# Embedding-gather flow control: completion semaphores of the row gathers and the waits that pace their issue

A Trainium2 kernel in raw Bass, reviewed for correctness before it was run.

## The reference

~~~python
import numpy as np
import jax
import jax.numpy as jnp
def _softmax(x, axis=-1):
    return jax.nn.softmax(x, axis=axis)
def _gelu(x):
    return jax.nn.gelu(x, approximate=True)
def _silu(x):
    return jax.nn.silu(x)
def _sigmoid(x):
    return jax.nn.sigmoid(x)
def _layernorm(x, axis=-1, eps=1e-05):
    m = jnp.mean(x, axis=axis, keepdims=True)
    v = jnp.var(x, axis=axis, keepdims=True)
    return (x - m) / jnp.sqrt(v + eps)
def _scatter_add(tgt, idx, src, axis=0):
    return tgt.at[idx].add(src)
def _segment_sum(src, seg, n):
    return jax.ops.segment_sum(src, seg, n)
kernel_name = 'mk_dlrm_tower_d1_rec_r8_0105bd'
def setup_inputs(seed: int=0):
    np.random.seed(seed)
    _w = jnp.asarray
    def _rec_inputs():
        import jax
        import jax.numpy as jnp
        _tk = jax.random.key(seed)
        dense_ctx = jax.random.normal(jax.random.fold_in(_tk, 190), (2048, 16), jnp.float32)
        ids = jnp.stack([jax.random.randint(jax.random.fold_in(_tk, 200 + f), (2048,), 0, v, jnp.int32) for f, v in enumerate([1000, 1250, 1000, 12500, 1000, 125000, 12500, 1000, 1000, 12500, 12500, 1000, 125000, 1000, 125000, 1250, 125000, 1250, 1000, 1250, 1000, 125000, 125000, 1000, 12500, 125000, 1000, 12500, 1250, 12500, 1250, 1000, 1000, 1000, 1000, 1250, 1000, 1250, 1000, 1250])], axis=1)
        tbl_0 = 0.05 * jax.random.normal(jax.random.fold_in(_tk, 500 + 0), (1000, 32), jnp.float32)
        tbl_1 = 0.05 * jax.random.normal(jax.random.fold_in(_tk, 500 + 1), (1250, 32), jnp.float32)
        tbl_2 = 0.05 * jax.random.normal(jax.random.fold_in(_tk, 500 + 2), (1000, 32), jnp.float32)
        tbl_3 = 0.05 * jax.random.normal(jax.random.fold_in(_tk, 500 + 3), (12500, 32), jnp.float32)
        tbl_4 = 0.05 * jax.random.normal(jax.random.fold_in(_tk, 500 + 4), (1000, 32), jnp.float32)
        tbl_5 = 0.05 * jax.random.normal(jax.random.fold_in(_tk, 500 + 5), (125000, 32), jnp.float32)
        tbl_6 = 0.05 * jax.random.normal(jax.random.fold_in(_tk, 500 + 6), (12500, 32), jnp.float32)
        tbl_7 = 0.05 * jax.random.normal(jax.random.fold_in(_tk, 500 + 7), (1000, 32), jnp.float32)
        tbl_8 = 0.05 * jax.random.normal(jax.random.fold_in(_tk, 500 + 8), (1000, 32), jnp.float32)
        tbl_9 = 0.05 * jax.random.normal(jax.random.fold_in(_tk, 500 + 9), (12500, 32), jnp.float32)
        tbl_10 = 0.05 * jax.random.normal(jax.random.fold_in(_tk, 500 + 10), (12500, 32), jnp.float32)
        tbl_11 = 0.05 * jax.random.normal(jax.random.fold_in(_tk, 500 + 11), (1000, 32), jnp.float32)
        tbl_12 = 0.05 * jax.random.normal(jax.random.fold_in(_tk, 500 + 12), (125000, 32), jnp.float32)
        tbl_13 = 0.05 * jax.random.normal(jax.random.fold_in(_tk, 500 + 13), (1000, 32), jnp.float32)
        tbl_14 = 0.05 * jax.random.normal(jax.random.fold_in(_tk, 500 + 14), (125000, 32), jnp.float32)
        tbl_15 = 0.05 * jax.random.normal(jax.random.fold_in(_tk, 500 + 15), (1250, 32), jnp.float32)
        tbl_16 = 0.05 * jax.random.normal(jax.random.fold_in(_tk, 500 + 16), (125000, 32), jnp.float32)
        tbl_17 = 0.05 * jax.random.normal(jax.random.fold_in(_tk, 500 + 17), (1250, 32), jnp.float32)
        tbl_18 = 0.05 * jax.random.normal(jax.random.fold_in(_tk, 500 + 18), (1000, 32), jnp.float32)
        tbl_19 = 0.05 * jax.random.normal(jax.random.fold_in(_tk, 500 + 19), (1250, 32), jnp.float32)
        tbl_20 = 0.05 * jax.random.normal(jax.random.fold_in(_tk, 500 + 20), (1000, 32), jnp.float32)
        tbl_21 = 0.05 * jax.random.normal(jax.random.fold_in(_tk, 500 + 21), (125000, 32), jnp.float32)
        tbl_22 = 0.05 * jax.random.normal(jax.random.fold_in(_tk, 500 + 22), (125000, 32), jnp.float32)
        tbl_23 = 0.05 * jax.random.normal(jax.random.fold_in(_tk, 500 + 23), (1000, 32), jnp.float32)
        tbl_24 = 0.05 * jax.random.normal(jax.random.fold_in(_tk, 500 + 24), (12500, 32), jnp.float32)
        tbl_25 = 0.05 * jax.random.normal(jax.random.fold_in(_tk, 500 + 25), (125000, 32), jnp.float32)
        tbl_26 = 0.05 * jax.random.normal(jax.random.fold_in(_tk, 500 + 26), (1000, 32), jnp.float32)
        tbl_27 = 0.05 * jax.random.normal(jax.random.fold_in(_tk, 500 + 27), (12500, 32), jnp.float32)
        tbl_28 = 0.05 * jax.random.normal(jax.random.fold_in(_tk, 500 + 28), (1250, 32), jnp.float32)
        tbl_29 = 0.05 * jax.random.normal(jax.random.fold_in(_tk, 500 + 29), (12500, 32), jnp.float32)
        tbl_30 = 0.05 * jax.random.normal(jax.random.fold_in(_tk, 500 + 30), (1250, 32), jnp.float32)
        tbl_31 = 0.05 * jax.random.normal(jax.random.fold_in(_tk, 500 + 31), (1000, 32), jnp.float32)
        tbl_32 = 0.05 * jax.random.normal(jax.random.fold_in(_tk, 500 + 32), (1000, 32), jnp.float32)
        tbl_33 = 0.05 * jax.random.normal(jax.random.fold_in(_tk, 500 + 33), (1000, 32), jnp.float32)
        tbl_34 = 0.05 * jax.random.normal(jax.random.fold_in(_tk, 500 + 34), (1000, 32), jnp.float32)
        tbl_35 = 0.05 * jax.random.normal(jax.random.fold_in(_tk, 500 + 35), (1250, 32), jnp.float32)
        tbl_36 = 0.05 * jax.random.normal(jax.random.fold_in(_tk, 500 + 36), (1000, 32), jnp.float32)
        tbl_37 = 0.05 * jax.random.normal(jax.random.fold_in(_tk, 500 + 37), (1250, 32), jnp.float32)
        tbl_38 = 0.05 * jax.random.normal(jax.random.fold_in(_tk, 500 + 38), (1000, 32), jnp.float32)
        tbl_39 = 0.05 * jax.random.normal(jax.random.fold_in(_tk, 500 + 39), (1250, 32), jnp.float32)
        _rk = jax.random.fold_in(_tk, 7)
        W_top1 = 0.0354441 * jax.random.normal(jax.random.fold_in(_tk, 801), (796, 512), jnp.float32)
        W_top2 = 0.0441942 * jax.random.normal(jax.random.fold_in(_tk, 802), (512, 256), jnp.float32)
        W_top3 = 0.0625 * jax.random.normal(jax.random.fold_in(_tk, 803), (256, 1), jnp.float32)
        b_top1 = jnp.zeros((512,), jnp.float32)
        b_top2 = jnp.zeros((256,), jnp.float32)
        return (dense_ctx, ids, tbl_0, tbl_1, tbl_2, tbl_3, tbl_4, tbl_5, tbl_6, tbl_7, tbl_8, tbl_9, tbl_10, tbl_11, tbl_12, tbl_13, tbl_14, tbl_15, tbl_16, tbl_17, tbl_18, tbl_19, tbl_20, tbl_21, tbl_22, tbl_23, tbl_24, tbl_25, tbl_26, tbl_27, tbl_28, tbl_29, tbl_30, tbl_31, tbl_32, tbl_33, tbl_34, tbl_35, tbl_36, tbl_37, tbl_38, tbl_39, W_top1, b_top1, W_top2, b_top2, W_top3)
    dense_ctx, ids, tbl_0, tbl_1, tbl_2, tbl_3, tbl_4, tbl_5, tbl_6, tbl_7, tbl_8, tbl_9, tbl_10, tbl_11, tbl_12, tbl_13, tbl_14, tbl_15, tbl_16, tbl_17, tbl_18, tbl_19, tbl_20, tbl_21, tbl_22, tbl_23, tbl_24, tbl_25, tbl_26, tbl_27, tbl_28, tbl_29, tbl_30, tbl_31, tbl_32, tbl_33, tbl_34, tbl_35, tbl_36, tbl_37, tbl_38, tbl_39, W_top1, b_top1, W_top2, b_top2, W_top3 = _rec_inputs()
    def _L0_rec_setup():
        import jax, jax.numpy as jnp
        import numpy as np
        NUM_FIELDS = 40
        _I_IDX, _J_IDX = np.triu_indices(NUM_FIELDS, k=1)
        key = jax.random.key(seed)
        k1, k2 = jax.random.split(key)
        batch, num_fields, embed_dim = (1024, NUM_FIELDS, 32)
        num_interactions = num_fields * (num_fields - 1) // 2
        embeddings = jax.random.normal(k1, (batch, num_fields, embed_dim), dtype=jnp.float32)
        W = jax.random.normal(k2, (num_interactions, embed_dim, embed_dim), dtype=jnp.float32)
        return {'embeddings': embeddings, 'W': W}
    _L0_rec_all = _L0_rec_setup()
    _L0_rec_in = {k: v for k, v in _L0_rec_all.items() if k in ('W',)}
    del _L0_rec_all
    return {'dense_ctx': dense_ctx, 'ids': ids, 'tbl_0': tbl_0, 'tbl_1': tbl_1, 'tbl_2': tbl_2, 'tbl_3': tbl_3, 'tbl_4': tbl_4, 'tbl_5': tbl_5, 'tbl_6': tbl_6, 'tbl_7': tbl_7, 'tbl_8': tbl_8, 'tbl_9': tbl_9, 'tbl_10': tbl_10, 'tbl_11': tbl_11, 'tbl_12': tbl_12, 'tbl_13': tbl_13, 'tbl_14': tbl_14, 'tbl_15': tbl_15, 'tbl_16': tbl_16, 'tbl_17': tbl_17, 'tbl_18': tbl_18, 'tbl_19': tbl_19, 'tbl_20': tbl_20, 'tbl_21': tbl_21, 'tbl_22': tbl_22, 'tbl_23': tbl_23, 'tbl_24': tbl_24, 'tbl_25': tbl_25, 'tbl_26': tbl_26, 'tbl_27': tbl_27, 'tbl_28': tbl_28, 'tbl_29': tbl_29, 'tbl_30': tbl_30, 'tbl_31': tbl_31, 'tbl_32': tbl_32, 'tbl_33': tbl_33, 'tbl_34': tbl_34, 'tbl_35': tbl_35, 'tbl_36': tbl_36, 'tbl_37': tbl_37, 'tbl_38': tbl_38, 'tbl_39': tbl_39, 'W_top1': W_top1, 'b_top1': b_top1, 'W_top2': W_top2, 'b_top2': b_top2, 'W_top3': W_top3, 'L0_rec_W': _L0_rec_in['W']}
def reference(dense_ctx, ids, tbl_0, tbl_1, tbl_2, tbl_3, tbl_4, tbl_5, tbl_6, tbl_7, tbl_8, tbl_9, tbl_10, tbl_11, tbl_12, tbl_13, tbl_14, tbl_15, tbl_16, tbl_17, tbl_18, tbl_19, tbl_20, tbl_21, tbl_22, tbl_23, tbl_24, tbl_25, tbl_26, tbl_27, tbl_28, tbl_29, tbl_30, tbl_31, tbl_32, tbl_33, tbl_34, tbl_35, tbl_36, tbl_37, tbl_38, tbl_39, W_top1, b_top1, W_top2, b_top2, W_top3, L0_rec_W):
    import jax
    import jax.numpy as jnp
    def _L0_rec_ref(embeddings, W):
        import jax, jax.numpy as jnp
        import numpy as np
        NUM_FIELDS = 40
        _I_IDX, _J_IDX = np.triu_indices(NUM_FIELDS, k=1)
        vi = embeddings[:, _I_IDX, :]
        vj = embeddings[:, _J_IDX, :]
        return jnp.einsum('bke,kef,bkf->bk', vi, W, vj)
    e = jnp.stack([tbl_0[ids[:, 0]], tbl_1[ids[:, 1]], tbl_2[ids[:, 2]], tbl_3[ids[:, 3]], tbl_4[ids[:, 4]], tbl_5[ids[:, 5]], tbl_6[ids[:, 6]], tbl_7[ids[:, 7]], tbl_8[ids[:, 8]], tbl_9[ids[:, 9]], tbl_10[ids[:, 10]], tbl_11[ids[:, 11]], tbl_12[ids[:, 12]], tbl_13[ids[:, 13]], tbl_14[ids[:, 14]], tbl_15[ids[:, 15]], tbl_16[ids[:, 16]], tbl_17[ids[:, 17]], tbl_18[ids[:, 18]], tbl_19[ids[:, 19]], tbl_20[ids[:, 20]], tbl_21[ids[:, 21]], tbl_22[ids[:, 22]], tbl_23[ids[:, 23]], tbl_24[ids[:, 24]], tbl_25[ids[:, 25]], tbl_26[ids[:, 26]], tbl_27[ids[:, 27]], tbl_28[ids[:, 28]], tbl_29[ids[:, 29]], tbl_30[ids[:, 30]], tbl_31[ids[:, 31]], tbl_32[ids[:, 32]], tbl_33[ids[:, 33]], tbl_34[ids[:, 34]], tbl_35[ids[:, 35]], tbl_36[ids[:, 36]], tbl_37[ids[:, 37]], tbl_38[ids[:, 38]], tbl_39[ids[:, 39]]], axis=1)
    z = _L0_rec_ref(e, L0_rec_W)
    z = z.reshape(z.shape[0], -1)
    h = jnp.concatenate([z, dense_ctx], axis=1)
    h = jnp.maximum(h @ W_top1 + b_top1, 0.0)
    h = jnp.maximum(h @ W_top2 + b_top2, 0.0)
    y = h @ W_top3
    return y
_drawn_inputs = setup_inputs
def setup_inputs(seed=0):
    import zlib
    import numpy as np
    out = dict(_drawn_inputs(seed))
    spreads = {'b_top1': (0.0, 0.1), 'b_top2': (0.0, 0.1)}
    factors = {}
    for name, (base, spread) in spreads.items():
        noise = np.random.default_rng([zlib.crc32(name.encode()), seed]).standard_normal(out[name].shape)
        drawn = base * np.exp(spread * noise) if base else spread * noise
        out[name] = jnp.asarray(drawn.astype(out[name].dtype))
    for name, factor in factors.items():
        out[name] = (out[name] * factor).astype(out[name].dtype)
    return out
~~~

## The kernel before

This version passed the check below.

~~~python
import math
from contextlib import ExitStack
import numpy as np
import concourse.bass as bass
from concourse import mybir
F32 = mybir.dt.float32
BF16 = mybir.dt.bfloat16
I32 = mybir.dt.int32
I16 = mybir.dt.int16
ACT = mybir.ActivationFunctionType
ALU = mybir.AluOpType
PART = 128
BATCH, FIELDS, EMB, DENSE = 2048, 40, 32, 16
HID1, HID2 = 512, 256
CHUNK = 512
CHUNKS = BATCH // CHUNK
Q = PART // EMB
GROUPS = FIELDS // Q
GATHERS = CHUNK // EMB
PAIRS = FIELDS * (FIELDS - 1) // 2
PER_KT = EMB // Q
DENSE_ROW = Q * (PER_KT - 1)
M1, M2 = HID1 // PART, HID2 // PART
MIXES = ((0, 1, 1, 1), (0, 0, 0, 1), (1, 1, 0, 0))
def plan_quads():
    quads = []
    for p in range(GROUPS // 2):
        c, g = 2 * p, 2 * p + 1
        mix = [("mix", p, k) for k in range(len(MIXES))]
        both = [[(0, g, ("group", c)), (1, g, mix[2]), (2, c, mix[1]), (3, c, mix[1])],
                [(0, c, ("group", g)), (1, c, mix[0]), (3, g, ("group", g)), (2, g, mix[2])]]
        of_c = [[(r, c, ("group", other)) for r in range(Q)] for other in range(c)]
        of_g = [[(r, g, ("group", other)) for r in range(Q)] for other in range(c)]
        quads += of_c + of_g[:2] + both + of_g[2:]
    return quads
def fields_of(tile):
    if tile[0] == "group":
        return [tile[1] * Q + q for q in range(Q)]
    return [(2 * tile[1] + side) * Q + q for q, side in enumerate(MIXES[tile[2]])]
def groups_in(tile):
    return {field // Q for field in fields_of(tile)}
QUAD = plan_quads()
QUADS = len(QUAD)
TOTAL = CHUNKS * QUADS
KT = -(-QUADS // PER_KT)
assert QUADS % PER_KT < PER_KT and {frozenset((g * Q + r, f)) for quad in QUAD for r, g, tile in quad for f in fields_of(tile)
                                    if f != g * Q + r} == {frozenset((a, b)) for b in range(FIELDS) for a in range(b)}
def groups_of(n):
    return {g for g in range(GROUPS) for _, moving, tile in QUAD[n] if g == moving or g in groups_in(tile)}
def mixed_of(n):
    return next((tile[1] for _, _, tile in QUAD[n] if tile[0] == "mix"), None)
def first_quad(g):
    return next(n for n in range(QUADS) if g in groups_of(n))
def last_quad(g):
    return [n for n in range(QUADS) if g in groups_of(n)][-1]
MIXED = [[n for n in range(QUADS) if mixed_of(n) == p] for p in range(GROUPS // 2)]
ROW_SLOTS, ET_SLOTS, PROD_SLOTS, IDS_SLOTS = 4, 14, 3, 3
PAIR_BANKS = 3
TRANSPOSE_AHEAD = 1
LOADS = [(0, 3), (3, 10), (10, 21), (21, 36), (36, QUADS)]
LAYERS = [(KT, M1), (M1, M2), (M2, 1)]
MLP_OUTS = M1 + M2 + 1
MLP_STEPS = [(layer_, m_, k_) for layer_, (ins_, outs_) in enumerate(LAYERS)
             for m_ in range(outs_) for k_ in range(ins_)]
def mlp_out(layer, m):
    return sum(outs for _, outs in LAYERS[:layer]) + m
HOT_ROWS = 1000
HOT_FIELDS = [0, 2, 4, 7, 8, 11, 13, 18, 20, 23, 26, 31, 32, 33, 34, 36]
PERM = HOT_FIELDS + [f for f in range(FIELDS) if f not in HOT_FIELDS]
HOT_GROUPS = len(HOT_FIELDS) // Q
HOT_COUNT = (4, 4, 4, 4)
HOTS = [(t, g) for t in range(CHUNKS) for g in range(HOT_COUNT[t])]
GATHERED = [(t, g) for t in range(CHUNKS) for g in range(HOT_COUNT[t], GROUPS)]
UNITS, PARTS_OF = 8, 3
HOT_SLOTS = 4
SPLITS = [(g, part) for g in range(HOT_GROUPS) for part in range(PARTS_OF - 1)]
def batches(t, steps):
    tiles = {}
    for step in steps:
        tiles.setdefault(step[1:4], []).append(step)
    made = []
    for at, tile in enumerate(tiles.values()):
        if t == CHUNKS - 1:
            starts = list(range(0, len(tile) - (at == 0), 2))
        else:
            starts = list(range(0, len(tile) - 1, 2)) if HOT_COUNT[t + 1] < HOT_GROUPS else [0, 4] if at < 2 else [0]
        made += [tile[a:b] for a, b in zip(starts, starts[1:] + [len(tile)])]
    return made
CYCLES = [(0,)] + [(at, at + 1) for at in range(1, TOTAL - 1, 2)] + [(TOTAL - 1,)]
def plan_sides():
    sides = {at: [] for at in range(TOTAL)}
    for h, at in ((2, 0), (3, 2)):
        for u in range(UNITS):
            sides[at + u // HOT_SLOTS].append(("hot", h, u))
    own = HOT_COUNT[0]
    units = [("hot", h, u) for h in range(own, own + HOT_COUNT[1]) for u in range(UNITS)]
    for k, unit in enumerate(units):
        sides[UNITS_FROM + k // 3 * 4 + k % 3].append(unit)
    for t in range(1, CHUNKS):
        steps = batches(t, [("mlp", t - 1) + step for step in MLP_STEPS])
        hots = [h for h, (t_, _) in enumerate(HOTS) if t_ == t + 1]
        twos = range(t * QUADS + 1, (t + 1) * QUADS, 2)
        blocks = []
        for batch in steps:
            blocks.append(batch)
            if batch[-1][2] == 0 and batch[-1][3] < len(hots) and batch[-1][4] == KT - 1:
                blocks += [(hots[batch[-1][3]], u) for u in range(0, UNITS, 2)]
        assert len(blocks) <= len(twos)
        for at, block in zip(twos, blocks):
            if isinstance(block, tuple):
                h, u = block
                sides[at].append(("hot", h, u))
                sides[at + 1].append(("hot", h, u + 1))
            else:
                sides[at] += block
    for k, n in enumerate(EARLY_AT):
        sides[(CHUNKS - 1) * QUADS + n].append(("mlp", CHUNKS - 1, 0, 0, k))
    return sides
UNITS_FROM = 7
EARLY_AT = (41, 41, 43, 45, 47)
SIDES = plan_sides()
def plan_look_ups():
    parts = {at: [] for at in range(TOTAL)}
    spread = 0
    for at, items in SIDES.items():
        for kind, *step in items:
            if kind == "hot":
                for part in range(PARTS_OF):
                    if HOTS[step[0]][0] == 1:
                        parts[UNITS_FROM + spread // 9 * 4 + max(0, spread % 9 - 1) // 2].append((*step, part))
                        spread += 1
                    else:
                        parts[at].append((*step, part))
    return parts
LOOK_UPS = plan_look_ups()
EARLY = [("mlp", CHUNKS - 1, 0, 0, k) for k in range(len(EARLY_AT))]
def by_scalar(h, u):
    t, g = HOTS[h]
    return [g > 1 and u == 5, ((h - HOT_COUNT[0]) * UNITS + u) % 3 > 0, u % 2 == 1][min(t, 2)]
def made_until(h, u, scalar):
    return sum(by_scalar(h_, u_) == scalar for h_ in range(len(HOTS)) for u_ in range(UNITS) if (h_, u_) <= (h, u))
MADE_AHEAD = 4
MAKES = {at: [] for at in range(TOTAL)}
MAKES[0] = [(2, u) for u in range(HOT_SLOTS, UNITS)]
for unit in range(UNITS):
    MAKES[3 if by_scalar(3, unit) else 1 + unit // HOT_SLOTS].append((3, unit))
for side_at, items in SIDES.items():
    for item in items:
        if item[0] == "hot" and HOTS[item[1]][0] > 1:
            MAKES[side_at - MADE_AHEAD].append(item[1:])
        elif item[0] == "hot" and HOTS[item[1]][0] == 1:
            MAKES[side_at - (2 if by_scalar(*item[1:]) else 4)].append(item[1:])
def steps_of(at):
    return [item for item in SIDES[at] if item[0] == "mlp"]
def use_of(item):
    return ("hot", item[1]) if item[0] == "hot" else ("mlp", item[1], mlp_out(item[2], item[3]))
USES = list(dict.fromkeys([("hot", 0), ("hot", 1)] + [use_of(item) for at in SIDES for item in SIDES[at]]))
USE_BEFORE = dict(zip(USES[1:], USES))
LAST_MADE = {unit[0]: at for at, made in MAKES.items() for unit in made}
IDS_AT = {}
for later in range(IDS_SLOTS + 2, len(HOTS)):
    IDS_AT.setdefault(LAST_MADE[later - IDS_SLOTS] + 2, []).append(later)
MIXED_AT = {t * QUADS + first_quad(2 * p + 1) - (2 if p == 0 else 0): (t, p) for t in range(CHUNKS) for p in range(GROUPS // 2)
            if (t, p) != (0, 0)}
FIRST_MIXES = [(0, 0, 0, 1), (0, 1, 0, 3), (0, 2, 2, 4), (1, 0, 1, 2), (1, 0, 2, 4), (1, 1, 3, 4), (1, 2, 0, 2)]
assert all({q for side_, k_, a, b in FIRST_MIXES if (side_, k_) == (side, k) for q in range(a, b)} ==
           {q for q in range(Q) if MIXES[k][q] == side} for side in range(2) for k in range(len(MIXES)))
PARTS_AT = list(range(GATHERS))
TWO_WORK, STEP_WORK, UNIT_WORK, PRODUCT_WORK = 4.25, 0.86, 0.62, 1.15
FIRST_AHEAD, LAST_AHEAD = 23, 6
def plan_work():
    now, halves, begins = 0, [], []
    for cycle in CYCLES:
        items = [item[0] for at in cycle for item in SIDES[at]]
        end = now + TWO_WORK * len(cycle) / 2 + STEP_WORK * items.count("mlp") + UNIT_WORK * items.count("hot")
        end = max(end, now + 2 * len(cycle) * PRODUCT_WORK)
        begins += [now, end - 3 * PRODUCT_WORK][:len(cycle)]
        halves += [now + 1.5 * PRODUCT_WORK, now + 2.5 * PRODUCT_WORK, end - PRODUCT_WORK, end][:2 * len(cycle)]
        now = end
    return halves, begins
def plan_gathers():
    _, begins = plan_work()
    needed = [begins[t * QUADS + first_quad(g) - TRANSPOSE_AHEAD] - LAST_AHEAD for t, g in GATHERED]
    due, now = [], -FIRST_AHEAD
    while len(due) < GATHERS * len(GATHERED):
        pace, k = min(((needed[k] - now) / (GATHERS * (k + 1) - len(due)), k) for k in range(len(due) // GATHERS, len(GATHERED)))
        due += [now + pace * i for i in range(GATHERS * (k + 1) - len(due))]
        now = needed[k]
    return due
HALVES_DONE, GATHERS_DUE = plan_work()[0], plan_gathers()
def halves_due(k, m):
    return sum(done <= GATHERS_DUE[k * GATHERS + m] for done in HALVES_DONE)
def units_due(k, m):
    return math.floor(2 * UNITS * (1 + GATHERS_DUE[k * GATHERS + m] / (FIRST_AHEAD - 5)))
def wait(engine, semaphore, count):
    if count > 0:
        engine.wait_ge(semaphore, count)
def hots_until(t, g):
    return HOTS.index((t, g)) + 1
def gathered_until(t, g):
    return sum(h <= (t, g) for h in GATHERED)
def build(nc, ids, bases, table, hot_ids, hot_table, dense, wt, w1, b1, w2, b2, w3, out):
    ctx = ExitStack()
    with ctx:
        def sb(name, shape, dt=F32):
            return ctx.enter_context(nc.sbuf_tensor(name, shape, dt))
        def sem(name):
            return ctx.enter_context(nc.semaphore(name))
        weights = sb("weights", [PART, QUADS, PART])
        rows = sb("rows", [PART, ROW_SLOTS, CHUNK])
        eT = sb("eT", [PART, ET_SLOTS + len(MIXES), CHUNK])
        prods = sb("prods", [PART, PROD_SLOTS, Q, CHUNK])
        zs = sb("zs", [PART, 2, KT, CHUNK])
        h1s = sb("h1s", [PART, M1, CHUNK])
        h2s = sb("h2s", [PART, M2, CHUNK])
        y_s = sb("y_s", [PART, CHUNK // Q])
        w1s = sb("w1s", [PART, KT, HID1])
        w2s = sb("w2s", [PART, M1, HID2])
        w3s = sb("w3s", [PART, M2])
        b1s = sb("b1s", [PART, M1])
        b2s = sb("b2s", [PART, M2])
        idx = sb("idx", [PART, GROUPS, CHUNKS, GATHERS], I32)
        base = sb("base", [PART, GROUPS], I32)
        dense_s = sb("dense_s", [DENSE, CHUNK])
        ids16 = sb("ids16", [PART, IDS_SLOTS, Q, CHUNK], I16)
        code = sb("code", [PART, UNITS], I32)
        minus_code = sb("minus_code", [PART, UNITS])
        ones = sb("ones", [PART, 1])
        hot = sb("hot", [PART, HOT_SLOTS, Q, CHUNK], BF16)
        parts = sb("parts", [PART, HOT_GROUPS, PARTS_OF, Q * UNITS * EMB], BF16)
        select = sb("select", [PART, EMB + DENSE_ROW])
        place = sb("place", [DENSE, Q, EMB])
        tps = ctx.enter_context(nc.psum_tensor("tps", [PART, PAIR_BANKS, 2, CHUNK], F32))
        zps = ctx.enter_context(nc.psum_tensor("zps", [PART, CHUNK], F32))
        mlp_ps = ctx.enter_context(nc.psum_tensor("mlp_ps", [PART, CHUNK], F32))
        spare = zs[:, :, :, :].rearrange("p a k c -> p (a k c)")
        group_cols = Q * UNITS * EMB
        raw_parts = [spare[:, g * group_cols:(g + 1) * group_cols] for g in range(HOT_GROUPS)]
        part_of = [[parts[:, g, part, :] for part in range(PARTS_OF)] for g in range(HOT_GROUPS)]
        between_banks = [mlp_ps[:, :]] * MLP_OUTS
        last_banks = [mlp_ps[:, :]] + [tps[:, at // 2, at % 2, :] for at in range(MLP_OUTS - 1)]
        ids_loaded = sem("ids_loaded")
        ids_based = sem("ids_based")
        rows_gathered = [sem(f"rows_gathered{s}") for s in range(ROW_SLOTS)]
        w_loaded = [sem(f"w_loaded{s}") for s in range(len(LOADS))]
        hot_ids_loaded = [sem(f"hot_ids_loaded{s}") for s in range(IDS_SLOTS)]
        hot_table_loaded = [sem(f"hot_table_loaded{g}") for g in range(HOT_GROUPS)]
        rounded = sem("rounded")
        remainder = sem("remainder")
        hot_made_dve = sem("hot_made_dve")
        hot_made_act = sem("hot_made_act")
        codes_turned = sem("codes_turned")
        distances = sem("distances")
        hot_used = sem("hot_used")
        hot_drained = sem("hot_drained")
        code_built = sem("code_built")
        consts_built = sem("consts_built")
        place_built = sem("place_built")
        mlp_loaded = sem("mlp_loaded")
        dense_loaded = sem("dense_loaded")
        transposed = sem("transposed")
        mixed = sem("mixed")
        mixed_first = sem("mixed_first")
        t_filled = sem("t_filled")
        multiplied = sem("multiplied")
        reduced = sem("reduced")
        z_drained = sem("z_drained")
        mlp_filled = sem("mlp_filled")
        mlp_drained = sem("mlp_drained")
        y_stored = sem("y_stored")
        gather_order = list(dict.fromkeys(g for _, g in GATHERED))
        def based_at(g):
            return gather_order.index(g) + 1
        def slot_free(engine, k):
            if k >= ET_SLOTS:
                t, g = divmod(k - ET_SLOTS, GROUPS)
                engine.wait_ge(multiplied, 2 * (t * QUADS + last_quad(g) + 1))
        def slot_of(t, g):
            return (t * GROUPS + g) % ET_SLOTS
        def group_there(engine, t, g):
            if g < HOT_COUNT[t]:
                engine.wait_ge(hot_drained, hots_until(t, g))
            else:
                engine.wait_ge(transposed, gathered_until(t, g))
        def groups_there(engine, t, n):
            for g in sorted(groups_of(n)):
                if first_quad(g) == n:
                    group_there(engine, t, g)
        block = ctx.enter_context(nc.Block())
        @block.sync
        def _(sp):
            def load_ids(h):
                t, g = HOTS[h]
                if h >= IDS_SLOTS:
                    wait(sp, hot_made_dve, made_until(h - IDS_SLOTS, UNITS - 1, False))
                    wait(sp, hot_made_act, made_until(h - IDS_SLOTS, UNITS - 1, True))
                sp.dma_start(ids16[:, h % IDS_SLOTS].rearrange("p q c -> p (q c)"),
                             hot_ids[0, g, t].partition_broadcast(PART)).then_inc(hot_ids_loaded[h % IDS_SLOTS], 16)
            def load_dense(t):
                wait(sp, reduced, (t - 1) * QUADS + PER_KT * (KT - 1) + 1)
                sp.dma_start(dense_s[:, :], dense[:, t * CHUNK:(t + 1) * CHUNK]).then_inc(dense_loaded, 16)
            def load_weights(a, b):
                for (from_, to), loaded in list(zip(LOADS, w_loaded))[a:b]:
                    sp.dma_start(weights[:, from_:to, :], wt[:, from_:to, :]).then_inc(loaded, 16)
            def mix(t, p):
                for g in (2 * p, 2 * p + 1):
                    group_there(sp, t, g)
                t_, p_ = divmod(t * len(MIXED) + p - 1, len(MIXED))
                wait(sp, multiplied, 2 * (t_ * QUADS + MIXED[p_][-1] + 1))
                for k, sides in enumerate(MIXES):
                    for side in range(2):
                        part = slice(EMB * sides.index(side), EMB * (sides.index(side) + sides.count(side)))
                        sp.dma_start(eT[part, ET_SLOTS + k, :],
                                     eT[part, slot_of(t, 2 * p + side), :]).then_inc(mixed, 16)
            def load_table(g):
                sp.dma_start(raw_parts[g], hot_table[:, g]).then_inc(hot_table_loaded[g], 16)
            sp.dma_start(idx[:], ids).then_inc(ids_loaded, 16)
            sp.dma_start(base[:], bases).then_inc(ids_loaded, 16)
            load_table(0)
            load_ids(0)
            load_table(1)
            load_ids(1)
            load_weights(0, 1)
            load_table(2)
            load_ids(2)
            load_table(3)
            load_weights(1, 2)
            load_ids(3)
            load_weights(2, len(LOADS))
            load_ids(4)
            for dst, src in ((w1s, w1), (w2s, w2), (w3s, w3), (b1s, b1), (b2s, b2)):
                sp.dma_start(dst[:], src).then_inc(mlp_loaded, 16)
            load_dense(0)
            for at in range(TOTAL):
                for h in IDS_AT.get(at, []):
                    load_ids(h)
                if at in MIXED_AT:
                    mix(*MIXED_AT[at])
                if at > 0 and at % QUADS == 0:
                    load_dense(at // QUADS)
        @block.gpsimd
        def _(pool):
            pool.iota(code[:, :], pattern=[[1, UNITS]], base=0, channel_multiplier=UNITS).then_inc(code_built, 1)
            pool.memset(place[:, :, :], 0.0).then_inc(place_built, 1)
            pool.wait_ge(place_built, 1)
            pool.affine_select(out=place[:, :, DENSE_ROW:], in_=place[:, :, DENSE_ROW:], compare_op=ALU.not_equal,
                               fill=1.0, base=0, pattern=[[-Q, Q], [-1, Q]],
                               channel_multiplier=1).then_inc(place_built, 1)
            for k, (t, g) in enumerate(GATHERED):
                wait(pool, ids_based, based_at(g))
                wait(pool, transposed, k - ROW_SLOTS + 1)
                for m in range(GATHERS):
                    if m in PARTS_AT:
                        if GATHERS_DUE[k * GATHERS + m] < 0:
                            wait(pool, hot_used, units_due(k, m))
                        else:
                            wait(pool, multiplied, halves_due(k, m))
                    pool.indirect_dma_start(
                        rows[:, k % ROW_SLOTS, m * EMB:(m + 1) * EMB], None, table,
                        bass.IndirectOffsetOnAxis(ap=idx[:, g, t, m:m + 1], axis=0),
                    ).then_inc(rows_gathered[k % ROW_SLOTS], 16)
        @block.scalar
        def _(act):
            def split_at(g, part):
                return SPLITS.index((g, part)) + 1
            def drain_z(t, kt):
                if t == 0 and kt == 0:
                    act.wait_ge(remainder, len(SPLITS))
                act.wait_ge(reduced, t * QUADS + min((kt + 1) * PER_KT, QUADS))
                act.activation(zs[:, t % 2, kt, :], zps[:, :], ACT.Copy).then_inc(z_drained, 1)
            def drain_mlp(t, banks, layer, m):
                out_tile = mlp_out(layer, m)
                act.wait_ge(mlp_filled, t * MLP_OUTS + out_tile + 1)
                if layer < 2:
                    dst, bias = [(h1s, b1s), (h2s, b2s)][layer]
                    act.activation(dst[:, m, :], banks[out_tile], ACT.Relu,
                                   bias=bias[:, m:m + 1]).then_inc(mlp_drained, 1)
                else:
                    wait(act, y_stored, t * 16)
                    act.activation(y_s[:, :], banks[out_tile][:, 0:CHUNK // Q],
                                   ACT.Copy).then_inc(mlp_drained, 1)
                    act.wait_ge(mlp_drained, t * MLP_OUTS + MLP_OUTS)
                    act.dma_start(out[0:1, t * CHUNK:(t + 1) * CHUNK].rearrange("o (q b) -> (o q) b", q=Q),
                                  y_s[0:PART:EMB, :]).then_inc(y_stored, 16)
            def round_part(g, part):
                if part == 0:
                    act.wait_ge(hot_table_loaded[g], 16)
                else:
                    act.wait_ge(remainder, split_at(g, part - 1))
                act.activation(part_of[g][part], raw_parts[g], ACT.Copy).then_inc(rounded, 1)
            def make_unit(h, u):
                if u == [by_scalar(h, u_) for u_ in range(UNITS)].index(True):
                    act.wait_ge(hot_ids_loaded[h % IDS_SLOTS], 16 * (h // IDS_SLOTS + 1))
                act.wait_ge(hot_used, h * UNITS + u - HOT_SLOTS + 1)
                columns = hot[:, (h * UNITS + u) % HOT_SLOTS].rearrange("p q c -> p (q c)")
                act.activation(columns, ids16[:, h % IDS_SLOTS].rearrange("p q c -> p (q c)"), ACT.Abs,
                               bias=minus_code[:, u:u + 1]).then_inc(distances, 1)
                act.wait_ge(distances, made_until(h, u, True))
                act.activation(columns, columns, ACT.Relu, scale=-1.0, bias=ones[:, 0:1]).then_inc(hot_made_act, 1)
            def mix_first(side):
                act.wait_ge(hot_drained, side + 1)
                for side_, k, a, b in FIRST_MIXES:
                    if side_ == side:
                        part = slice(EMB * a, EMB * b)
                        act.activation(eT[part, ET_SLOTS + k, :], eT[part, slot_of(0, side), :],
                                       ACT.Copy).then_inc(mixed_first, 1)
            def drain_hot(h):
                t, g = HOTS[h]
                act.wait_ge(hot_used, (h + 1) * UNITS)
                slot_free(act, t * GROUPS + g)
                act.activation(eT[:, slot_of(t, g), :], mlp_ps[:, :], ACT.Copy).then_inc(hot_drained, 1)
            def drain_sums(at):
                if at >= 0 and (at % QUADS == QUADS - 1 or at % QUADS % PER_KT == PER_KT - 1):
                    drain_z(at // QUADS, at % QUADS // PER_KT)
            def drain_tiles(steps):
                for _, t, layer, m, k in steps:
                    if k == LAYERS[layer][0] - 1:
                        drain_mlp(t, between_banks, layer, m)
            round_part(0, 0)
            round_part(0, 1)
            act.wait_ge(code_built, 1)
            act.activation(minus_code[:, :], code[:, :], ACT.Copy, scale=-1.0).then_inc(codes_turned, 1)
            round_part(1, 0)
            round_part(1, 1)
            round_part(2, 0)
            drain_hot(0)
            mix_first(0)
            drain_hot(1)
            round_part(2, 1)
            mix_first(1)
            round_part(3, 0)
            act.wait_ge(codes_turned, 1)
            act.wait_ge(consts_built, 2 + Q)
            make_unit(2, 5)
            round_part(3, 1)
            for cycle in CYCLES:
                at = cycle[0]
                if at == QUADS + 1:
                    act.wait_ge(mlp_loaded, 16 * 5)
                units = [unit for quad in cycle for unit in MAKES[quad] if by_scalar(*unit) and unit != (2, 5)]
                for unit in units:
                    if HOTS[unit[0]][0] < 2:
                        make_unit(*unit)
                drain_tiles(steps_of(at))
                drain_sums(at - 1)
                if len(cycle) == 2:
                    drain_sums(at)
                for kind, *step in [item for quad in cycle for item in SIDES[quad]]:
                    if kind == "hot" and step[1] == UNITS - 1:
                        drain_hot(step[0])
                for unit in units:
                    if HOTS[unit[0]][0] > 1:
                        make_unit(*unit)
            drain_z(CHUNKS - 1, KT - 1)
            for layer, (_, outs) in enumerate(LAYERS):
                for m in range(outs):
                    drain_mlp(CHUNKS - 1, last_banks, layer, m)
            act.wait_ge(y_stored, 16 * CHUNKS)
        @block.vector
        def _(dve):
            def rest(g, part):
                dve.wait_ge(rounded, SPLITS.index((g, part)) + 1)
                if part == 1:
                    dve.wait_ge(remainder, SPLITS.index((g, 0)) + 1)
                dst = raw_parts[g] if part == 0 else part_of[g][2]
                dve.tensor_tensor(dst, raw_parts[g], part_of[g][part], ALU.subtract).then_inc(remainder, 1)
            def make_unit(h, u):
                if h == 0 and u == 0:
                    dve.wait_ge(code_built, 1)
                if u == [by_scalar(h, u_) for u_ in range(UNITS)].index(False):
                    dve.wait_ge(hot_ids_loaded[h % IDS_SLOTS], 16 * (h // IDS_SLOTS + 1))
                wait(dve, hot_used, h * UNITS + u - HOT_SLOTS + 1)
                dve.tensor_scalar(hot[:, (h * UNITS + u) % HOT_SLOTS], ids16[:, h % IDS_SLOTS],
                                  code[:, u:u + 1], None, ALU.is_equal).then_inc(hot_made_dve, 1)
            def transpose(k):
                t, g = GATHERED[k]
                dve.wait_ge(rows_gathered[k % ROW_SLOTS], (k // ROW_SLOTS + 1) * (16 * GATHERS))
                slot_free(dve, t * GROUPS + g)
                dve.transpose(eT[:, slot_of(t, g), :], rows[:, k % ROW_SLOTS, :]).then_inc(transposed, 1)
            dve.wait_ge(ids_loaded, 32)
            for g in gather_order:
                group = idx[:, g].rearrange("p t m -> p (t m)")
                dve.tensor_tensor(group, group, base[:, g:g + 1].to_broadcast([PART, CHUNKS * GATHERS]),
                                  ALU.add).then_inc(ids_based, 1)
            dve.memset(select[:, :], 0.0).then_inc(consts_built, 1)
            dve.wait_ge(consts_built, 1)
            for q in range(Q):
                dve.memset(select[EMB * q:EMB * (q + 1), DENSE_ROW + q:DENSE_ROW + q + 1],
                           1.0).then_inc(consts_built, 1)
            dve.memset(ones[:, :], 1.0).then_inc(consts_built, 1)
            rest(0, 0)
            for u in range(2):
                make_unit(0, u)
            rest(0, 1)
            for u in range(2, UNITS):
                make_unit(0, u)
                if u == 4:
                    rest(1, 0)
            rest(1, 1)
            for u in range(UNITS):
                make_unit(1, u)
            rest(2, 0)
            for u in range(HOT_SLOTS):
                make_unit(2, u)
            rest(2, 1)
            done = 0
            for at in range(TOTAL):
                t, n = divmod(at, QUADS)
                ahead = min(at + TRANSPOSE_AHEAD, TOTAL - 1)
                ahead = (ahead // QUADS, max(max(groups_of(n)) for n in range(ahead % QUADS + 1)))
                while done < len(GATHERED) and GATHERED[done] <= ahead:
                    transpose(done)
                    done += 1
                groups_there(dve, t, n)
                if mixed_of(n) is not None:
                    if at < 2:
                        dve.wait_ge(mixed_first, len(FIRST_MIXES))
                    else:
                        dve.wait_ge(mixed, 16 * 2 * len(MIXES) * (t * len(MIXED) + mixed_of(n)))
                for half in range(2):
                    a, b = [slot_of(t, tile[1]) if tile[0] == "group" else ET_SLOTS + tile[2]
                            for _, _, tile in QUAD[n][2 * half:2 * half + 2]]
                    tiles = eT[:, a, :].unsqueeze(1).to_broadcast([PART, 2, CHUNK]) if a == b else eT[:, a:b + 1:b - a, :]
                    dve.wait_ge(t_filled, 2 * at + half + 1)
                    dve.tensor_tensor(prods[:, at % PROD_SLOTS, 2 * half:2 * half + 2, :],
                                      tps[:, (2 * at + half) % PAIR_BANKS, :, :], tiles, ALU.mult).then_inc(multiplied, 1)
                if at == 0:
                    rest(3, 0)
                for unit in MAKES[at]:
                    if not by_scalar(*unit):
                        make_unit(*unit)
                if at == 0:
                    rest(3, 1)
        @block.tensor
        def _(pe):
            def transform(at):
                t, n = divmod(at, QUADS)
                if t == 0 and n in [a for a, _ in LOADS]:
                    pe.wait_ge(w_loaded[[a for a, _ in LOADS].index(n)], 16)
                groups_there(pe, t, n)
                for half in range(2):
                    wait(pe, multiplied, 2 * at + half - PAIR_BANKS + 1)
                    for bank, (r, g, _) in enumerate(QUAD[n][2 * half:2 * half + 2]):
                        part = slice(EMB * r, EMB * (r + 1))
                        last = pe.matmul(tps[:, (2 * at + half) % PAIR_BANKS, bank, :], weights[part, n, :],
                                         eT[part, slot_of(t, g), :], start=True, stop=True)
                    last.then_inc(t_filled, 1)
            def add_dense(t):
                pe.wait_ge(dense_loaded, 16 * (t + 1))
                if t == 0:
                    pe.wait_ge(place_built, 2)
                for r in range(Q):
                    pe.matmul(zps[EMB * r:EMB * (r + 1), :], place[:, r, :],
                              dense_s[:, :], start=True, stop=False)
            def reduce(at):
                t, n = divmod(at, QUADS)
                kt, slot = divmod(n, PER_KT)
                if slot == 0:
                    wait(pe, z_drained, t * KT + kt)
                    if kt == KT - 1:
                        add_dense(t)
                pe.wait_ge(multiplied, 2 * at + 2)
                off = DENSE_ROW - Q * slot
                for bank, (r, _, _) in enumerate(QUAD[n]):
                    last = pe.matmul(zps[EMB * r:EMB * (r + 1), :], select[:, off:off + EMB],
                                     prods[:, at % PROD_SLOTS, bank, :],
                                     start=kt < KT - 1 and slot == 0, stop=slot == PER_KT - 1 or n == QUADS - 1)
                last.then_inc(reduced, 1)
            def bank_free(use):
                kind, *before = USE_BEFORE[use]
                if kind == "hot":
                    pe.wait_ge(hot_drained, before[0] + 1)
                else:
                    pe.wait_ge(mlp_drained, before[0] * MLP_OUTS + before[1] + 1)
            def look_up(h, u, part):
                t, g = HOTS[h]
                at = h * UNITS + u
                if part == 0:
                    if u == 0 and h > 0:
                        bank_free(("hot", h))
                    if by_scalar(h, u):
                        pe.wait_ge(hot_made_act, made_until(h, u, True))
                    else:
                        pe.wait_ge(hot_made_dve, made_until(h, u, False))
                if t == 0 and u == 0:
                    if part < 2:
                        pe.wait_ge(rounded, SPLITS.index((g, part)) + 1)
                    else:
                        pe.wait_ge(remainder, SPLITS.index((g, 1)) + 1)
                for q in range(Q):
                    col = (q * UNITS + u) * EMB
                    last = pe.matmul(mlp_ps[EMB * q:EMB * (q + 1), :], part_of[g][part][:, col:col + EMB],
                                     hot[:, at % HOT_SLOTS, q, :], start=u == 0 and part == 0,
                                     stop=u == UNITS - 1 and part == PARTS_OF - 1)
                if part == PARTS_OF - 1:
                    last.then_inc(hot_used, 1)
            def look_ups(at):
                for step in LOOK_UPS[at]:
                    look_up(*step)
            def mlp(t, banks, layer, m, k):
                out_tile = mlp_out(layer, m)
                if k == 0 and banks is between_banks:
                    bank_free(("mlp", t, out_tile))
                if m == 0 and layer > 0:
                    pe.wait_ge(mlp_drained, t * MLP_OUTS + mlp_out(layer - 1, k) + 1)
                if layer == 0 and m == 0:
                    pe.wait_ge(z_drained, t * KT + k + 1)
                end = k == LAYERS[layer][0] - 1
                if layer < 2:
                    last = pe.matmul(banks[out_tile], [w1s, w2s][layer][:, k, m * PART:(m + 1) * PART],
                                     [zs[:, t % 2, k, :], h1s[:, k % M1, :]][layer], start=k == 0, stop=end)
                else:
                    for q in range(Q):
                        last = pe.matmul(banks[out_tile][EMB * q:EMB * q + 1, 0:CHUNK // Q], w3s[:, k:k + 1],
                                         h2s[:, k, q * CHUNK // Q:(q + 1) * CHUNK // Q], start=k == 0, stop=end)
                if end:
                    last.then_inc(mlp_filled, 1)
            for h in range(2):
                for u in range(UNITS):
                    for part in range(PARTS_OF):
                        look_up(h, u, part)
            pe.wait_ge(consts_built, 1 + Q)
            for cycle in CYCLES:
                at = cycle[0]
                steps = steps_of(at)
                if at == QUADS + 1:
                    pe.wait_ge(mlp_loaded, 16 * 5)
                together = len(steps) > 0
                transform(at)
                if not together and at > 0:
                    reduce(at - 1)
                for _, t, layer, m, k in steps:
                    mlp(t, between_banks, layer, m, k)
                look_ups(at)
                if len(cycle) == 2:
                    transform(at + 1)
                if together:
                    reduce(at - 1)
                if len(cycle) == 2:
                    reduce(at)
                    look_ups(at + 1)
            reduce(TOTAL - 1)
            wait(pe, mlp_drained, (CHUNKS - 1) * MLP_OUTS)
            for layer, (ins, outs) in enumerate(LAYERS):
                for k in range(ins):
                    for m in range(outs):
                        if ("mlp", CHUNKS - 1, layer, m, k) not in EARLY:
                            mlp(CHUNKS - 1, last_banks, layer, m, k)
def kernel(**inputs):
    import concourse.bacc as bacc
    from concourse.bass_utils import run_bass_kernel_spmd
    x = {name: np.asarray(a) for name, a in inputs.items()}
    ids = x["ids"][:, PERM].reshape(CHUNKS, GATHERS, EMB, GROUPS, Q).transpose(4, 2, 3, 0, 1)
    ids = ids.reshape(PART, GROUPS, CHUNKS, GATHERS)
    tables = [x[f"tbl_{f}"] for f in range(FIELDS)]
    first = np.cumsum([0] + [len(a) for a in tables[:-1]], dtype=np.int32)
    bases = np.repeat(first[PERM].reshape(GROUPS, Q).T, EMB, axis=0)
    hot_ids = np.ascontiguousarray(x["ids"][:, HOT_FIELDS]).view(np.int16)
    hot_ids = hot_ids.reshape(CHUNKS, CHUNK, HOT_GROUPS, Q, 2).transpose(4, 2, 0, 3, 1)
    hot_table = np.zeros((HOT_GROUPS, Q, PART * UNITS, EMB), tables[0].dtype)
    for at, f in enumerate(HOT_FIELDS):
        hot_table[at // Q, at % Q, :HOT_ROWS] = tables[f]
    hot_table = hot_table.reshape(HOT_GROUPS, Q, PART, UNITS * EMB).transpose(2, 0, 1, 3)
    number = {}
    for a in range(FIELDS):
        for b in range(a + 1, FIELDS):
            number[a, b] = len(number)
    w = x["L0_rec_W"]
    wt = np.zeros((Q, EMB, QUADS, Q, EMB), w.dtype)
    w1 = np.zeros((KT, PART, HID1), x["W_top1"].dtype)
    met = set()
    for n in range(QUADS):
        for r, g, tile in QUAD[n]:
            for q, place in enumerate(fields_of(tile)):
                a, b = PERM[place], PERM[g * Q + r]
                if a == b or number[min(a, b), max(a, b)] in met:
                    continue
                met.add(number[min(a, b), max(a, b)])
                k = number[min(a, b), max(a, b)]
                wt[r, :, n, q, :] = w[k].T if a < b else w[k]
                w1[n // PER_KT, EMB * r + Q * (n % PER_KT) + q] = x["W_top1"][k]
    for d in range(DENSE):
        w1[KT - 1, EMB * (d // Q) + DENSE_ROW + d % Q] = x["W_top1"][PAIRS + d]
    arrays = {
        "ids": ids,
        "bases": bases,
        "table": np.concatenate(tables),
        "hot_ids": hot_ids.reshape(2, HOT_GROUPS, CHUNKS, Q * CHUNK),
        "hot_table": hot_table.reshape(PART, HOT_GROUPS, Q * UNITS * EMB),
        "dense": x["dense_ctx"].T,
        "wt": wt.reshape(PART, QUADS, PART),
        "w1": w1.transpose(1, 0, 2),
        "b1": x["b_top1"].reshape(M1, PART).T,
        "w2": x["W_top2"].reshape(M1, PART, HID2).transpose(1, 0, 2),
        "b2": x["b_top2"].reshape(M2, PART).T,
        "w3": x["W_top3"].reshape(M2, PART).T,
    }
    arrays = {f"in_{name}": np.ascontiguousarray(a) for name, a in arrays.items()}
    nc = bacc.Bacc("TRN2", target_bir_lowering=False, num_devices=1)
    aps = {name: nc.dram_tensor(name, a.shape, mybir.dt.from_np(a.dtype), kind="ExternalInput").ap()
           for name, a in arrays.items()}
    out = nc.dram_tensor("out_y", (BATCH, 1), F32, kind="ExternalOutput").ap()
    build(nc, aps["in_ids"], aps["in_bases"], aps["in_table"], aps["in_hot_ids"],
          aps["in_hot_table"], aps["in_dense"], aps["in_wt"],
          aps["in_w1"], aps["in_b1"], aps["in_w2"], aps["in_b2"], aps["in_w3"], out.rearrange("b o -> o b"))
    r = run_bass_kernel_spmd(nc, [arrays], core_ids=[0])
    return r.results[0]["out_y"]
~~~

## The change

The change bounds how many indirect row gathers the GpSimd queue has outstanding. Each row slot gets `IN_FLIGHT = 2` completion semaphores, used alternately by even and odd gathers. Before issuing a gather, the pool engine waits until the gather two places earlier has landed, with slot, semaphore and count computed by `landed`. The vector engine then waits on both semaphores of a slot before it transposes that slot.

~~~diff
--- before.py
+++ after.py
@@ -165,8 +165,9 @@
 FIRST_MIXES = [(0, 0, 0, 1), (0, 1, 0, 3), (0, 2, 2, 4), (1, 0, 1, 2), (1, 0, 2, 4), (1, 1, 3, 4), (1, 2, 0, 2)]
 assert all({q for side_, k_, a, b in FIRST_MIXES if (side_, k_) == (side, k) for q in range(a, b)} ==
            {q for q in range(Q) if MIXES[k][q] == side} for side in range(2) for k in range(len(MIXES)))
 PARTS_AT = list(range(GATHERS))
+IN_FLIGHT = 2
 TWO_WORK, STEP_WORK, UNIT_WORK, PRODUCT_WORK = 4.25, 0.86, 0.62, 1.15
 FIRST_AHEAD, LAST_AHEAD = 23, 6
 def plan_work():
     now, halves, begins = 0, [], []
@@ -189,8 +190,11 @@
     return due
 HALVES_DONE, GATHERS_DUE = plan_work()[0], plan_gathers()
 def halves_due(k, m):
     return sum(done <= GATHERS_DUE[k * GATHERS + m] for done in HALVES_DONE)
+def landed(k, m):
+    i = k * GATHERS + m
+    return i // GATHERS % ROW_SLOTS, i % IN_FLIGHT, 16 * ((i // GATHERS // ROW_SLOTS * GATHERS + i % GATHERS) // IN_FLIGHT + 1)
 def units_due(k, m):
     return math.floor(2 * UNITS * (1 + GATHERS_DUE[k * GATHERS + m] / (FIRST_AHEAD - 5)))
 def wait(engine, semaphore, count):
     if count > 0:
@@ -240,9 +244,9 @@
         between_banks = [mlp_ps[:, :]] * MLP_OUTS
         last_banks = [mlp_ps[:, :]] + [tps[:, at // 2, at % 2, :] for at in range(MLP_OUTS - 1)]
         ids_loaded = sem("ids_loaded")
         ids_based = sem("ids_based")
-        rows_gathered = [sem(f"rows_gathered{s}") for s in range(ROW_SLOTS)]
+        rows_gathered = [[sem(f"rows_gathered{s}_{turn}") for turn in range(IN_FLIGHT)] for s in range(ROW_SLOTS)]
         w_loaded = [sem(f"w_loaded{s}") for s in range(len(LOADS))]
         hot_ids_loaded = [sem(f"hot_ids_loaded{s}") for s in range(IDS_SLOTS)]
         hot_table_loaded = [sem(f"hot_table_loaded{g}") for g in range(HOT_GROUPS)]
         rounded = sem("rounded")
@@ -350,16 +354,19 @@
                 wait(pool, ids_based, based_at(g))
                 wait(pool, transposed, k - ROW_SLOTS + 1)
                 for m in range(GATHERS):
                     if m in PARTS_AT:
+                        if k * GATHERS + m >= IN_FLIGHT:
+                            slot, turn, count = landed(k, m - IN_FLIGHT)
+                            pool.wait_ge(rows_gathered[slot][turn], count)
                         if GATHERS_DUE[k * GATHERS + m] < 0:
                             wait(pool, hot_used, units_due(k, m))
                         else:
                             wait(pool, multiplied, halves_due(k, m))
                     pool.indirect_dma_start(
                         rows[:, k % ROW_SLOTS, m * EMB:(m + 1) * EMB], None, table,
                         bass.IndirectOffsetOnAxis(ap=idx[:, g, t, m:m + 1], axis=0),
-                    ).then_inc(rows_gathered[k % ROW_SLOTS], 16)
+                    ).then_inc(rows_gathered[k % ROW_SLOTS][m % IN_FLIGHT], 16)
         @block.scalar
         def _(act):
             def split_at(g, part):
                 return SPLITS.index((g, part)) + 1
@@ -473,9 +480,10 @@
                 dve.tensor_scalar(hot[:, (h * UNITS + u) % HOT_SLOTS], ids16[:, h % IDS_SLOTS],
                                   code[:, u:u + 1], None, ALU.is_equal).then_inc(hot_made_dve, 1)
             def transpose(k):
                 t, g = GATHERED[k]
-                dve.wait_ge(rows_gathered[k % ROW_SLOTS], (k // ROW_SLOTS + 1) * (16 * GATHERS))
+                for turn in range(IN_FLIGHT):
+                    dve.wait_ge(rows_gathered[k % ROW_SLOTS][turn], (k // ROW_SLOTS + 1) * (16 * GATHERS // IN_FLIGHT))
                 slot_free(dve, t * GROUPS + g)
                 dve.transpose(eT[:, slot_of(t, g), :], rows[:, k % ROW_SLOTS, :]).then_inc(transposed, 1)
             dve.wait_ge(ids_loaded, 32)
             for g in gather_order:
~~~

## The check

The check is the build for the chip, then a run in the instruction-level simulator with its race detector on. The run must end, and the outputs must be finite and agree with the reference within bounds. The ways it can end:

A. it passes
B. a data race: two accesses to the same memory (SBUF, PSUM or DRAM) that nothing orders, a PSUM bank conflict among them
C. a semaphore race: a wait that different increments can meet, or an increment or clear that is not ordered with a wait and can change what the wait sees
D. deadlock or hang: instructions wait on each other for ever, whether the build finds the cycle, the simulator stops, or the run times out
E. NaN or inf turns up in an output or on the way
F. wrong values: finite, but they differ from the reference by more than the check allows
G. a read of memory that was never written or still holds another tile's data, or an access out of bounds
H. the build refuses the kernel: no space, an operand or instruction that the hardware rules do not allow, or a check of the builder such as low-precision accumulation
I. the chip stops the program with an error

## The review, before the run

**Counts.** `GATHERS` is 512/32 = 16, `ROW_SLOTS` is 4 and `GATHERED` has 4·6 = 24 entries, so there are 384 gathers. Gather i = 16k+m increments `rows_gathered[k % ROW_SLOTS][m % IN_FLIGHT]` by 16. `landed` picks the turn as `i % IN_FLIGHT`, which equals m % 2 because 16 is even. Each use of a slot puts 8 gathers on each turn, which is 128. The gather's ordinal on its semaphore is 8·(k//4) + m//2 + 1, and the expression in `landed` reduces to exactly that.

**Edges of `landed`.**
- k=0, m=2 gives i=0: slot 0, turn 0, count 16.
- k=0, m=3 gives i=1: slot 0, turn 1, count 16.
- k=1, m=0 passes m=-2, so i=14: slot 0, turn 0, count 16·(14//2+1) = 128, the last even gather of slot 0.
- k=1, m=1 gives i=15: turn 1, count 128.
- k=4, m=0 gives i=62: slot 3, turn 0, count 128.
- k=4, m=2 gives i=64: slot 0, turn 0, count 16·(16//2+1) = 144, one gather into the second use.

The guard `k * GATHERS + m >= IN_FLIGHT` skips only the first two gathers. `PARTS_AT` is all of 0..15, so no gather escapes the wait.

**Semaphore ambiguity.** This place deserves the least trust, because intermediate counts are now waited on. The Trainium skill's page "DMA: Bandwidth & Descriptors" warns that two transfers in flight on one semaphore can meet a wait before the earlier one has landed. When gather i issues, i-2 and everything before it has landed. Only i-1 can still be in flight, and it uses the other turn, so each semaphore has at most one gather outstanding. At a slot change, i-1 and i use different slots as well.

**Reuse of a slot's semaphores.** The next increments on slot k%4 come from gather group k+4, after `wait(pool, transposed, k - ROW_SLOTS + 1)`. That count is reached only after transpose k, which follows both DVE waits. The pool's own waits on the slot's last gathers occur at k+1, m=0 and 1, earlier in its program. No increment can overtake an outstanding wait.

**Data order on `rows`.** The transpose waits on both turns for `(k // ROW_SLOTS + 1) * (16 * GATHERS // IN_FLIGHT)`, or 128 per use, 768 at the end. The two waits cover all 16 gathers, as the old wait for 256 did. Overwriting `rows` is still held by `transposed`. Reads of `idx` are still held by `ids_based`.

**Deadlock.** The new pool waits depend only on gathers already issued by the same queue. Those transfers need nothing further from any engine, so no cycle is added. The pacing waits on `hot_used` and `multiplied` keep their values. Issue can slow down, but 384 gathers held to two at a time is not a hang.

**Resources and names.** Four more semaphores bring the total to about 45. No SBUF or PSUM allocation changes. The names `slot`, `turn` and `count` are local to the pool function. The only consumers of `rows_gathered` are the pool wait, the gather increment and `transpose`, and all three index both levels.

**Unchanged.** PSUM banks, mixing, look-ups, the MLP and host layouts are untouched. The arithmetic is the same, so values and finiteness should match the passing version.

Chances: A 94%, B 1%, C 2%, D 1.5%, E 0.2%, F 0.3%, G 0.3%, H 0.5%, I 0.2%.

Forecast: A

## The result

The version passed the check. It also gave the right result on a Trainium2 chip.

## An earlier try

An earlier version of this change failed with a semaphore race:

~~~text
SemaphoreRace: Pool (I-303) waits for semaphore $102 rows_gathered0 >= 16, which can be met by Pool (I-297) (incremented it to 16) and also by Pool (I-300) (incremented it to 32): on hardware the wait may pass after either.
~~~

From that version to this one:

~~~diff
--- before.py
+++ after.py
@@ -192,8 +192,8 @@
 def halves_due(k, m):
     return sum(done <= GATHERS_DUE[k * GATHERS + m] for done in HALVES_DONE)
 def landed(k, m):
-    i = k * GATHERS + m - IN_FLIGHT
-    return i // GATHERS % ROW_SLOTS, 16 * (i // GATHERS // ROW_SLOTS * GATHERS + i % GATHERS + 1)
+    i = k * GATHERS + m
+    return i // GATHERS % ROW_SLOTS, i % IN_FLIGHT, 16 * ((i // GATHERS // ROW_SLOTS * GATHERS + i % GATHERS) // IN_FLIGHT + 1)
 def units_due(k, m):
     return math.floor(2 * UNITS * (1 + GATHERS_DUE[k * GATHERS + m] / (FIRST_AHEAD - 5)))
 def wait(engine, semaphore, count):
@@ -245,7 +245,7 @@
         last_banks = [mlp_ps[:, :]] + [tps[:, at // 2, at % 2, :] for at in range(MLP_OUTS - 1)]
         ids_loaded = sem("ids_loaded")
         ids_based = sem("ids_based")
-        rows_gathered = [sem(f"rows_gathered{s}") for s in range(ROW_SLOTS)]
+        rows_gathered = [[sem(f"rows_gathered{s}_{turn}") for turn in range(IN_FLIGHT)] for s in range(ROW_SLOTS)]
         w_loaded = [sem(f"w_loaded{s}") for s in range(len(LOADS))]
         hot_ids_loaded = [sem(f"hot_ids_loaded{s}") for s in range(IDS_SLOTS)]
         hot_table_loaded = [sem(f"hot_table_loaded{g}") for g in range(HOT_GROUPS)]
@@ -356,8 +356,8 @@
                 for m in range(GATHERS):
                     if m in PARTS_AT:
                         if k * GATHERS + m >= IN_FLIGHT:
-                            slot, count = landed(k, m)
-                            pool.wait_ge(rows_gathered[slot], count)
+                            slot, turn, count = landed(k, m - IN_FLIGHT)
+                            pool.wait_ge(rows_gathered[slot][turn], count)
                         if GATHERS_DUE[k * GATHERS + m] < 0:
                             wait(pool, hot_used, units_due(k, m))
                         else:
@@ -365,7 +365,7 @@
                     pool.indirect_dma_start(
                         rows[:, k % ROW_SLOTS, m * EMB:(m + 1) * EMB], None, table,
                         bass.IndirectOffsetOnAxis(ap=idx[:, g, t, m:m + 1], axis=0),
-                    ).then_inc(rows_gathered[k % ROW_SLOTS], 16)
+                    ).then_inc(rows_gathered[k % ROW_SLOTS][m % IN_FLIGHT], 16)
         @block.scalar
         def _(act):
             def split_at(g, part):
@@ -481,7 +481,8 @@
                                   code[:, u:u + 1], None, ALU.is_equal).then_inc(hot_made_dve, 1)
             def transpose(k):
                 t, g = GATHERED[k]
-                dve.wait_ge(rows_gathered[k % ROW_SLOTS], (k // ROW_SLOTS + 1) * (16 * GATHERS))
+                for turn in range(IN_FLIGHT):
+                    dve.wait_ge(rows_gathered[k % ROW_SLOTS][turn], (k // ROW_SLOTS + 1) * (16 * GATHERS // IN_FLIGHT))
                 slot_free(dve, t * GROUPS + g)
                 dve.transpose(eT[:, slot_of(t, g), :], rows[:, k % ROW_SLOTS, :]).then_inc(transposed, 1)
             dve.wait_ge(ids_loaded, 32)
~~~

## Why

The riskiest place is a wait on an intermediate count of a DMA semaphore, and the earlier try decides that question. There each slot had one semaphore, `[sem(f"rows_gathered{s}") for s in range(ROW_SLOTS)]`, and the pool engine waited for the gather two places back. At k=0, m=2 the old `landed` gave i=0, slot 0 and count 16. That is the only trip with a count of 16 on slot 0. Gathers 0 and 1 were both outstanding, and both increment `rows_gathered0` by 16. The tool reported that the wait `>= 16` "can be met by Pool (I-297) (incremented it to 16) and also by Pool (I-300) (incremented it to 32)". A count of 16 therefore did not say that gather 0 had landed.

The Trainium skill's page "DMA: Bandwidth & Descriptors" gives the reason. A transfer's 16 increments come from engines that finish independently, so two transfers in flight on one semaphore can fill the count together. Its rule is one semaphore per in-flight slot.

**One gather per semaphore.** The present version increments `rows_gathered[k % ROW_SLOTS][m % IN_FLIGHT]`. Before gather i it runs `pool.wait_ge(rows_gathered[slot][turn], count)` for gather i−2. Gather i−2 uses the same turn as gather i, so when i issues only i−1 can be outstanding. Gather i−1 is on the other turn. The number of turns equals the look-back distance, and that equality removes the ambiguity.

**Counts across slots and uses.** `GATHERS` is 16, so each use of a slot adds 8·16 = 128 to each turn.
- At k=1, m=0, `landed(1, -2)` gives i=14: slot 0, turn 0, count 128. That is the last even gather of slot 0.
- At k=4, m=2, i=64 gives slot 0, turn 0, count 144. That is the first gather of the second use.

**The reader of `rows`.** The transpose waits on both turns for `(k // ROW_SLOTS + 1) * (16 * GATHERS // IN_FLIGHT)`, so all 16 gathers have landed. Gathers 14 and 15 issue only after 12 and 13 have landed, so the last increment alone reaches 128 on each turn. A slot is refilled only after `wait(pool, transposed, k - ROW_SLOTS + 1)`, so no later use can add to a count still being waited on. The old wait for all 256 on one semaphore was unambiguous, because a total needs every increment.

**No deadlock.** Each new wait names a gather that stands earlier in the pool's own program. Those transfers wait on nothing further.

**Small slips that would break it (not run).**
- Looking three gathers back with two turns could leave i−2 and i of one slot in flight on one semaphore, which is the same race as before.
- `IN_FLIGHT = 3` would make `i % IN_FLIGHT` differ from `m % IN_FLIGHT` for some k, since 16 is not a multiple of 3. Gather 16 increments turn 0, while `landed` would name turn 1.
- Waiting only on turn 0 in `transpose` would leave the slot's last gather, gather 15, unordered. Gathers up to 12 are still covered, because the pool engine waited for them before it issued gather 14.

**Not settled.** No time is shown, so whether limiting the gathers to two helps or slows the kernel is open. `IN_FLIGHT` values other than 2 were not run.

## On a chip

The version gave the right result on a Trainium2 chip, but no run shown varies the order in which the 16 DMA engines finish. That the result should not depend on that order rests on the code, which keeps one gather in flight per semaphore, and on the Trainium skill's page "DMA: Bandwidth & Descriptors", by which a full increment means the data has landed.

## The review in hindsight

The forecast was right, and the deciding step was the right one: "Only i-1 can still be in flight, and it uses the other turn, so each semaphore has at most one gather outstanding." That is the property the earlier try lacked, and the review picked it as the place deserving least trust before the tool message was known. It also closed the two neighbouring questions with numbers: the slot change at i=14 and the second use at i=64.

One thing was left thin. The review notes that `i % IN_FLIGHT` equals `m % 2` "because 16 is even", but does not say that the scheme needs `IN_FLIGHT` to divide `GATHERS`. The code does not assert this, so a later change of the constant could break the indexing. It does not affect this version.

## What to carry to other kernels

When a change adds a wait on a partial count of a DMA semaphore, list every transfer that may be in flight on that semaphore at that moment; with more than one, the count names none of them. Give each in-flight transfer its own semaphore, and check that the number of semaphores is at least the look-back distance of the wait. A wait for the total of every increment issued so far on a semaphore does not have this ambiguity by itself; check that nothing later can add to that semaphore before the counted increments have landed.
